# A change to a kernel

A Trainium2 kernel in raw Bass. Each change is traced through the code before it is run; then its result is given, and at the end why.

## The inputs

The reference program's inputs, by name, type and shape:

~~~text
x: float32 [4, 1024, 256]
ctx_768: float32 [4, 77, 192]
mask_BxS2_bk0: bool [4, 77]
g_xattn: float32 [2]
g_ffn: float32 [2]
L0_xattn_ln_x_g: float32 [192]
L0_xattn_ln_x_b: float32 [192]
L0_xattn_ln_l_g: float32 [256]
L0_xattn_ln_l_b: float32 [256]
L0_xattn_qn_g: float32 [64]
L0_xattn_kn_g: float32 [64]
L0_xattn_Wq: float32 [256, 256]
L0_xattn_Wkv: float32 [512, 192]
L0_xattn_Wlkv: float32 [512, 256]
L0_xattn_Wo: float32 [256, 256]
L0_xattn_bo: float32 [256]
L0_ffn_Wr: float32 [256, 64]
L0_ffn_br: float32 [64]
L0_ffn_Wup: float32 [64, 256, 64]
L0_ffn_bup: float32 [64, 64]
L0_ffn_Wgate: float32 [64, 256, 64]
L0_ffn_bgate: float32 [64, 64]
L0_ffn_Wdown: float32 [64, 64, 256]
L0_ffn_bdown: float32 [64, 256]
L1_xattn_Wq: float32 [256, 1024]
L1_xattn_Wk: float32 [192, 1024]
L1_xattn_Wv: float32 [192, 1024]
L1_xattn_Wo: float32 [1024, 256]
L1_xattn_bo: float32 [256]
L1_ffn_clip_x: float32 [1]
L1_ffn_clip_down: float32 [1]
L1_ffn_w_gate: float32 [704, 256]
L1_ffn_w_up: float32 [704, 256]
L1_ffn_w_down: float32 [256, 704]
~~~

## The kernel

This version passes the check below. Parts that the changes do not touch are left out, as marked.

~~~python
from contextlib import ExitStack
import concourse.bass as bass
from concourse import mybir
ALU = mybir.AluOpType
ACT = mybir.ActivationFunctionType
F32 = mybir.dt.float32
F16 = mybir.dt.float16
BF16 = mybir.dt.bfloat16
U32 = mybir.dt.uint32
U8 = mybir.dt.uint8
X = mybir.AxisListType.X
EPS = 1e-5
# ... lines 13 to 21 left out
class Mark:
    def __init__(self, q, index):
        self.q, self.index = q, index
class Queue:
    def __init__(self, sem, behind=0):
        self.sem, self.items, self.behind = sem, [], behind
    def add(self, fn, *after):
        after = flat(after)
        if self.behind and len(self.items) >= self.behind:
            after.append(Mark(self, len(self.items) - self.behind))
        self.items.append((fn, after))
        return Mark(self, len(self.items) - 1)
    def value(self, index):
        return self.counts[index]
class Group:
    def __init__(self, sem):
        self.sem, self.n = sem, 0
# ... lines 39 to 43 left out
        for _, after in q.items:
# ... lines 45 to 53 left out
def play(eng, q):
    seen = {}
    for i, (fn, after) in enumerate(q.items):
        need = {}
        for m in after:
            v = m.q.value(m.index)
            k = id(m.q)
            if v > seen.get(k, 0) and v > need.get(k, (0, None))[0]:
                need[k] = (v, m.q.sem)
        for k, (v, sem) in need.items():
            eng.wait_ge(sem, v)
            seen[k] = v
        ins = fn(eng)
        if i in q.wanted:
            ins.then_inc(q.sem, 1)
class Ring:
    def __init__(self, slots):
        self.slots, self.used, self.at = slots, [[] for _ in slots], -1
    def next(self):
        self.at = (self.at + 1) % len(self.slots)
        return self.slots[self.at], self.used[self.at], self.at
    def free(self, i, *marks):
        self.used[i] = list(marks)
def build(nc, I, out):
    ctx = ExitStack()
    with ctx:
        emit(nc, I, out, ctx)
def emit(nc, I, out, ctx):
# ... lines 82 to 88 stand in the diff
        groups.append(g)
        return g
    def load(g, dst, src, *after, q=None):
        g.n += 1
        def go(e):
            e.dma_start(dst, src).then_inc(g.sem, 16)
        (q or sp).add(go, *after)
        return Mark(g, 0)
    ps = ctx.enter_context(nc.psum_tensor("ps", [128, 8, 512], F32))
    WORDS = 53100
    arena = ctx.enter_context(nc.sbuf_tensor("arena", [128, WORDS], F32))
    def bank(i, n=1):
        return ps[:, i, :] if n == 1 else ps[:, i:i + n, :].rearrange("p b n -> p (b n)")
    class Area:
        def __init__(self, lo, hi):
            self.at, self.hi = lo, hi
        def take(self, shape, dt=F32):
            n = 1
            for s in shape:
                n *= s
            words = n if dt in (F32, U32) else (n + 1) // 2 if dt in (F16, BF16) else (n + 3) // 4
            v = arena[:, self.at:self.at + words]
            self.at += words
            assert self.at <= self.hi, (self.at, self.hi)
            if dt is not F32:
                v = v.bitcast(dt)
            if v.shape[1] != n:
                v = v[:, 0:n]
            if len(shape) > 1:
                names = "abcd"[:len(shape)]
                v = v.rearrange("p (%s) -> p %s" % (" ".join(names), " ".join(names)),
                                **{c: s for c, s in zip(names[1:], shape[1:])})
            return v
    def rep(ap, shape):
        return ap.to_broadcast(shape)
    def mm(o, l, r, start, stop, *after):
        return pe.add(lambda e: e.matmul(o, l, r, start=start, stop=stop, skip_group_check=True), *after)
    def tp(o, i, idt, *after):
        return pe.add(lambda e: e.transpose(o, i, idt), *after)
    def mm3(o, L, R, start, stop, *after):
        pairs = ((0, 0), (0, 1), (1, 0))
        for n, (a, b) in enumerate(pairs):
            m = mm(o, L[a], R[b], start and n == 0, stop and n == 2, *(after if n == 0 else ()))
        return m
    def ts(o, i, s1, s2, o0, o1, *after, q=None):
        if s2 is None:
            return (q or dve).add(lambda e: e.tensor_scalar(o, i, s1, None, o0), *after)
        return (q or dve).add(lambda e: e.tensor_scalar(o, i, s1, s2, o0, o1), *after)
    def tt(o, a, b, op, *after, q=None):
        return (q or dve).add(lambda e: e.tensor_tensor(o, a, b, op), *after)
    def stt(o, a, s, b, o0, o1, *after):
        return dve.add(lambda e: e.scalar_tensor_tensor(out=o, in0=a, scalar=s, in1=b, op0=o0, op1=o1), *after)
    def red(o, i, op, *after, **kw):
        return dve.add(lambda e: e.tensor_reduce(o, i, X, op, **kw), *after)
    def cp(o, i, *after, q=None):
        q = q or dve
        if q is act:
            return act.add(lambda e: e.copy(o, i), *after)
        return q.add(lambda e: e.tensor_copy(o, i), *after)
    def actv(o, i, f, *after, bias=0.0, scale=1.0):
        if f is ACT.Copy:
            return act.add(lambda e: e.activation(o, i, f, scale=scale), *after)
        return act.add(lambda e: e.activation(o, i, f, bias=bias, scale=scale), *after)
    def ms(o, v, *after, q=None):
        return (q or pool).add(lambda e: e.memset(o, v), *after)
    def power(o, i, e_ap, *after):
        return tt(o, i, e_ap, ALU.pow, *after, q=pool)
    A = Area(0, WORDS)
    xs = A.take([32, 256])
    ident = A.take([128])
    ones = A.take([128])
    half = A.take([64])
# ... lines 161 to 163 left out
    gat = A.take([8])
    zero = A.take([1])
    BASE = A.at
# ... lines 167 to 172 left out
    m_id = pool.add(lambda e: e.affine_select(out=ident, in_=ident, compare_op=ALU.is_equal, fill=0.0, base=0,
# ... lines 174 to 178 left out
    x_done = [gx[i // 8] for i in range(32)]
    def stats(g, rstd_after=None, folded=False):
        for i in range(4 * g, 4 * g + 4):
            k = i % 4
            s = dve.add(lambda e, i=i, k=k: e.bn_stats(st6[:, k, :], xs[:, i, :]), x_done[i], rstd_after)
            a = dve.add(lambda e, i=i, k=k: e.bn_aggr(mv[:, i, :], st6[:, k, :]), s)
        w = rst[:, 4 * g:4 * g + 4]
        v = mv[:, 4 * g:4 * g + 4, 1]
        if folded:
            m = ts(w, v, 1.0 + EPS, EPS * EPS, ALU.mult, ALU.add, a)
        else:
            m = ts(w, v, EPS, None, ALU.add, None, a)
        return power(w, w, half[:, 0:4], m, m_const)
    busy = [[] for _ in range(8)]
    def claim(*banks):
        return [m for b in banks for m in busy[b]]
    def release(banks, *marks):
        for b in banks:
            busy[b] = list(marks)
    def split(hi, lo, src, *after, q=None, **kw):
        a = cp(hi, src, *after, q=q)
        return a, tt(lo, src, hi, ALU.subtract, a, *after, q=None if q is act else q)
    def turn(xh, XTh, XTl, g, col, banks, rstd, xh_free, xt_free):
        norm = []
        for i in range(4 * g, 4 * g + 4):
            norm.append(ts(xh[:, i % 4, :], xs[:, i, :], mv[:, i, 0:1], rst[:, i:i + 1], ALU.subtract, ALU.mult,
                           rstd, x_done[i], xh_free))
        outs = []
        for k in range(2):
            b = banks[k]
            for t in range(4):
                m = tp(bank(b)[:, 128 * t:128 * t + 128], xh[:, t, 128 * k:128 * k + 128], ident,
                       norm[t], m_id, *(claim(b) if t == 0 else ()))
            h = cp(XTh[:, k, col:col + 512], bank(b), m, xt_free, q=act)
            lo = tt(XTl[:, k, col:col + 512], bank(b), XTh[:, k, col:col + 512], ALU.subtract, h, m, xt_free)
# ... lines 214 to 223 stand in the diff
        bL, bC = L.take([768]), L.take([512])
        WLh, WLl = L.take([2, 768], F16), L.take([2, 768], F16)
        WCh, WCl = L.take([2, 512], F16), L.take([2, 512], F16)
        WOh, WOl = L.take([2, 256], F16), L.take([2, 256], F16)
        cx, cs6, cmv, crs = L.take([4, 192]), L.take([4, 6]), L.take([4, 2]), L.take([4])
        CTh, CTl = L.take([2, 4, 77], F16), L.take([2, 4, 77], F16)
        KC, VC = L.take([4, 4, 128]), L.take([4, 4, 65])
# ... lines 231 to 250 stand in the diff
            load(gw, WL[:, k, 256:768], I["WlkvT"][128 * k:128 * k + 128, :])
            load(gw, WO[:, k, :], I["WoT"][128 * k:128 * k + 128, :])
            n = 128 - 64 * k
            load(gw, WC[0:n, k, :], I["WkvT"][128 * k:128 * k + n, :])
            load(gw, cg[0:n, k:k + 1], I["ln_x_g"][128 * k:128 * k + n].unsqueeze(1))
            load(gw, cb[0:n, k:k + 1], I["ln_x_b"][128 * k:128 * k + n].unsqueeze(1))
            load(gw, lg[:, k:k + 1], I["ln_l_g"][128 * k:128 * k + 128].unsqueeze(1))
            load(gw, lb[:, k:k + 1], I["ln_l_b"][128 * k:128 * k + 128].unsqueeze(1))
            load(gw, g2[64 * k:64 * k + 64, :], I["qn_g"].unsqueeze(1))
            load(gw, kg[64 * k:64 * k + 64, :], I["kn_g"].unsqueeze(1))
        load(gw, boB, I["bo0"].partition_broadcast(128))
        load(gw, mu, I["mask"].rearrange("b j -> (b j)").partition_broadcast(128))
        load(gw, cx[0:77], I["ctx"].rearrange("b j c -> j b c"))
        for b in range(4):
            load(gw, mcu[0:77, b:b + 1], I["mask"][b].unsqueeze(1))
        w = Mark(gw, 0)
        ts(boB, boB, gat[:, 4:5], None, ALU.mult, None, w, m_gate)
        a = cp(mb, mu, w)
        m_mask = ts(mn, mb, -1.0, 1.0, ALU.mult, ALU.add, a)
# ... lines 270 to 278 stand in the diff
        for k, n in ((0, 128), (1, 64)):
            mC = mm(bank(2), rep(cb[0:n, k:k + 1], [n, 128]), WC[0:n, k, :], k == 0, k == 1, w)
        a = cp(bL, bank(0, 2)[:, 0:768], m)
        c = cp(bC, bank(2), mC)
        release([0, 1], a)
        release([2], c)
        m_bias = [a, c]
        m_W = []
        for k in range(2):
            m = ts(WL[:, k, :], WL[:, k, :], lg[:, k:k + 1], None, ALU.mult, None, a)
            m_W += split(WLh[:, k, :], WLl[:, k, :], WL[:, k, :], m)
            n = 128 - 64 * k
# ... lines 291 to 296 stand in the diff
        m = ts(crs[0:77], cmv[0:77, :, 1], EPS, None, ALU.add, None, m)
        r = power(crs[0:77], crs[0:77], half[0:77, 0:4], m, m_const)
        for b in range(4):
            m = ts(cx[0:77, b, :], cx[0:77, b, :], cmv[0:77, b, 0:1], crs[0:77, b:b + 1], ALU.subtract, ALU.mult, r)
            t0 = tp(bank(3)[:, 77 * b:77 * b + 77], cx[0:77, b, 0:128], ident[0:77, 0:77], m, m_id)
            t1 = tp(bank(4)[0:64, 77 * b:77 * b + 77], cx[0:77, b, 128:192], ident[0:77, 0:77])
        m_CT = []
        for k, bk, n, t in ((0, 3, 128, t0), (1, 4, 64, t1)):
            src = bank(bk)[0:n, 0:308]
            h, l = CTh[0:n, k].rearrange("p b j -> p (b j)"), CTl[0:n, k].rearrange("p b j -> p (b j)")
            a = cp(h, src, t, q=act)
# ... lines 308 to 326 left out
        m_KC = []
        for b in range(4):
            kv = KC[0:77, b]
            n = tt(kv[:, :, 0:64], kv[:, :, 0:64], rep(css[0:77, b, :].unsqueeze(2), [77, 4, 64]), ALU.mult, m)
            n = cp(kv[:, :, 64:128], kv[:, :, 0:64], n)
            bk = b % 2
            for h in range(4):
                t = tp(bank(bk)[:, 77 * h:77 * h + 77], kv[:, h, :], ident[0:77, 0:77], n, claim(bk))
            dst, lo = KAc[:, b], KBc[0:64, b]
            src = bank(bk)[:, 0:308].rearrange("p (h j) -> p h j", h=4)
            a = cp(dst, src, t, q=act)
# ... lines 338 to 445 stand in the diff
                lb_ = KB[0:65, h, 128 * c:128 * c + 128] if c < 8 else KBc[0:65, b, h, :]
# ... lines 447 to 462 stand in the diff
                    m = mm(bank(bk)[:, 65 * t:65 * t + 65], P[0:nk_, sl, 128 * t:128 * t + 128], v,
                           c == 0 and t == 0, c == 8 and t == 3, a, m_V, m_VC, m_ones, claim(bk) if c == 0 else ())
# ... lines 465 to 507 stand in the diff
        WD = [M.take([32, 256], F16) for _ in range(2)]
        SEL = M.take([32, 128], F16)
        FS = M.take([4096], F16)
        XT = [[M.take([2, 512], F16) for _ in range(2)] for _ in range(2)]
        stg = M.take([4096])
        STG = [stg[:, 1024 * i:1024 * i + 1024] for i in range(4)]
        stg23 = stg[:, 2048:4096]
        xh = M.take([4, 256])
        wr, WR = M.take([2, 64]), [M.take([2, 64], F16) for _ in range(2)]
        brB, bup, bgt = M.take([64]), M.take([32]), M.take([32])
        bd, BD = M.take([256]), [M.take([256], F16) for _ in range(2)]
# ... lines 519 to 522 left out
        W = Area(work, M.at)
# ... lines 524 to 548 left out
        xh_free, xt_free, lg_free = end, [end, end], end
        for g in range(8):
            r = stats(g)
            o, xh_free = turn(xh, XT[g % 2][0], XT[g % 2][1], g, 0, (0, 1), r, xh_free, xt_free[g % 2])
# ... lines 553 to 592 left out
        for n, (src, hi, lo, key) in enumerate(jobs):
            s = (n + 1) % 4
            st = STG[s] if len(src.shape) == 2 else STG[s].rearrange("p (c d) -> p c d", c=4)
# ... lines 596 to 600 left out
        src = SC
        bufs = [B1, B2]
        nb = 0
# ... lines 604 to 606 left out
        def spread(k):
            nonlocal src, prev, nb
            while k >= 1:
                dst = bufs[nb % 2]
# ... lines 611 to 615 left out
        for lv in range(11):
            k = 1 << lv
            dst = bufs[nb % 2]
# ... lines 619 to 627 left out
        mg = stg23
        a = tt(mg[0:64], src[0:64], swp[0:64][:, ::-1], ALU.min, m, stg_free[2], stg_free[3])
        b_ = tt(mg[64:128], src[64:128], swp[64:128][:, ::-1], ALU.max, m, stg_free[2], stg_free[3])
        prev, src = [a, b_], mg
# ... lines 632 to 654 left out
        for s in range(11):
            T = 2 if s == 0 else 8
# ... lines 657 to 670 left out
        m1 = mm(bank(1)[0:64, 0:64], up64[0:64], eq_, True, True, m_up, claim(1))
        m2 = mm(bank(2)[0:64, 0:1], ones[0:64, 0:64], sc[0:64, 0:1], True, True, claim(2))
# ... lines 673 to 707 left out
        for q in range(4):
# ... lines 709 to 720 left out
            for h in range(2):
# ... lines 722 to 724 left out
                c0 = 2048 * h + 512 * q
# ... lines 726 to 730 left out
        steps = [(g, c) for g in range(8) for c in range(32)]
        hready = {}
        s_free, h_free = [m_FS, m_FS], [m_FS] * 3
        xts = {}
        def widen(s):
# ... lines 736 to 759 left out
            hh = cp(Hh[q], Hf[n], h, h_free[q], q=act)
            hl = tt(Hl[q], Hf[n], Hh[q], ALU.subtract, hh)
            hready[s] = (q, hh, hl)
        def narrow(s):
            g, c = steps[s]
            q, hh, hl = hready[s]
# ... lines 766 to 777 left out
            if c == 31:
                for u in range(2):
# ... lines 780 to 784 left out
                    x_done[i] = x_done[i + 1] = d
            return m
        for s in range(len(steps) + 2):
            if s < len(steps):
                widen(s)
            if s >= 2:
                m = narrow(s - 2)
        return [m, x_done[31], hready[255][1], hready[255][2]]
    def layer1_attention(end):
        L = Area(BASE, WORDS)
        NJ = 1232
# ... lines 796 to 870 stand in the diff
        xts, st = {}, {}
        SL = ((0, 512), (512, 1024), (1024, NJ))
        def score(i):
            nonlocal xh_free
            g, t, b = i // 4, i % 4, i // 8
            X_ = XT[g % 2]
            if t == 0:
                r = stats(g)
                xts[g], xh_free = turn(xh, X_[0], X_[1], g, 0, (6, 7), r, xh_free, xt_free[g % 2])
            bk = 3 * (i % 2)
# ... lines 881 to 887 stand in the diff
        def soften(i):
            bk = 3 * (i % 2)
            q = i % 3
            s3 = bank(bk, 3)[:, 0:NJ].rearrange("p (h j) -> p h j", h=16)
            p3 = P[q].rearrange("p (h j) -> p h j", h=16)
            m = red(sm[q][:, 0:16], s3, ALU.max, st[i], p_free[q])
            a = tt(p3, s3, rep(sm[q][:, 0:16].unsqueeze(2), [128, 16, 77]), ALU.subtract, m)
            release([bk, bk + 1, bk + 2], a)
            st[i] = actv(P[q], P[q], ACT.Exp, a)
        def norm(i):
# ... lines 898 to 902 left out
        def gather(i):
            q, b = i % 3, i // 8
            T = PT[i % 2]
            ev = []
            for c0 in (0, 4, 8):
# ... lines 908 to 912 left out
                pieces = ((128, 0, n),) if c0 < 8 else ((128, 0, 1), (80, 1, 2))
                parts = [(bank(6)[0:rows, 128 * u0:128 * u1].rearrange("p (c t) -> p c t", t=128),
                          T[0][0:rows, c0 + u0:c0 + u1, :], T[1][0:rows, c0 + u0:c0 + u1, :])
                         for rows, u0, u1 in pieces]
                for src, hi, lo in parts:
                    a = cp(hi, src, m, pt_free[i % 2], q=act)
                for src, hi, lo in parts:
                    d = tt(lo, src, hi, ALU.subtract, a)
                release([6], a, d)
                ev += [a, d]
            p_free[q] = m
# ... lines 924 to 930 stand in the diff
            release([7], d)
            x_done[i] = tt(y, y, boB, ALU.add, d)
            return [m, x_done[i], a]
        for i in range(NT + 2):
            if i < NT:
                score(i)
            if 1 <= i <= NT:
                norm(i - 1)
            if i < NT:
                soften(i)
            if i >= 2:
                last = gather(i - 2)
        return last
    def layer1_ffn(end):
        L = Area(BASE, WORDS)
        H = L.take([6, 4096])
        XH = L.take([32, 256])
        WG, WU = L.take([2, 704], BF16), L.take([2, 704], BF16)
# ... lines 949 to 958 left out
        w0 = L.at
        R = Area(BASE, w0)
        wg, wu, wd = R.take([6, 256]), R.take([6, 256]), R.take([2, 704])
        HQ = [L.take([6, 512], BF16) for _ in range(2)]
        gw = group("w3")
        for dst, nm in ((wg, "wgate"), (wu, "wup")):
# ... lines 965 to 972 left out
        for n, src in enumerate((wg, wu)):
# ... lines 974 to 980 left out
        for n, src in enumerate((wg, wu)):
# ... lines 982 to 992 left out
        m_W = []
        for n, (src, dst) in enumerate(((wg, WG), (wu, WU))):
# ... lines 995 to 1012 left out
        m_W = a
# ... lines 1014 to 1034 left out
        for g in range(8):
# ... lines 1036 to 1047 left out
            for c in range(6):
                r_ = 128 if c < 5 else 64
                bg, bu = n % 3, 3 + n % 3
                for k in range(2):
                    m1 = mm(bank(bg)[0:r_], WG[:, k, 128 * c:128 * c + r_], Xq[:, k, :], k == 0, k == 1, o, m_W, claim(bg))
# ... lines 1053 to 1074 left out
        for g in range(8):
# ... lines 1076 to 1083 left out
            b0 = 2 * (g % 3)
# ... lines 1085 to 1098 left out
    end = layer0_attention()
    end = layer0_moe(end)
    end = layer1_attention(end)
    end = layer1_ffn(end)
# ... lines 1103 to 1107 left out
    def _(e):
        play(e, sp)
    @block.tensor
    def _(e):
        play(e, pe)
    @block.vector
    def _(e):
        play(e, dve)
    @block.scalar
    def _(e):
        play(e, act)
    @block.gpsimd
    def _(e):
        play(e, pool)
def kernel(**inputs):
# ... lines 1123 to 1128 left out
    A = {
# ... lines 1130 to 1150 left out
    arrays, I = {}, {}
    for k, a in A.items():
        arrays["in_" + k] = a
        I[k] = nc.dram_tensor("in_" + k, a.shape, mybir.dt.from_np(a.dtype), kind="ExternalInput").ap()
# ... lines 1155 to 1158 left out
~~~

## The check

Each version is built for the chip and then run in the instruction-level simulator with its race detector on. The run must end, and the outputs must be finite and agree with the reference within bounds. A version can fail by a data race, a semaphore race, a deadlock, NaN or inf, wrong values, a read of memory that it has not written, or a refusal by the build. The simulator fills memory that was never written with NaN and refuses most reads of bytes that still belong to an earlier tile.

## Change 1, to the kernel above

~~~diff
--- before.py
+++ after.py
@@ -82,7 +82,7 @@
     def sem(name):
         return ctx.enter_context(nc.semaphore(name))
     pe, sp = Queue(sem("s_pe")), Queue(sem("s_sp"))
-    dve, act, pool = (Queue(sem("s_" + n), 1) for n in ("dve", "act", "pool"))
+    dve, act, pool = (Queue(sem("s_" + n), 1 if n == "pool" else 2) for n in ("dve", "act", "pool"))
     groups = []
     def group(name):
         g = Group(sem("d_" + name))
@@ -214,10 +214,100 @@
             release([b], h, lo)
             outs += [h, lo]
         return outs, m
+    def both(a, na, b, nb):
+        due = 0.0
+        for _ in a:
+            due += nb / na
+            while due >= 1:
+                next(b, None)
+                due -= 1
+        for _ in b:
+            pass
+    def dve_mark():
+        return Mark(dve, len(dve.items) - 1)
+    def act_mark():
+        return Mark(act, len(act.items) - 1)
+    def pe_mark():
+        return Mark(pe, len(pe.items) - 1)
+    MQD = nc.dram_tensor("mq_scratch", [2, 2, 128, 4, 1232], F16).ap()
+    VWD = nc.dram_tensor("vw_scratch", [4, 1232, 256], F32).ap()
+    scratch = []
+    def prepare1(lo, hi, set_free):
+        L = Area(lo, hi)
+        WA, WB, T = L.take([8, 256]), L.take([2, 1024]), L.take([8, 308])
+        cT = L.take([2, 308])
+        s0 = L.at
+        SM = [L.take([4, 616], F16) for _ in range(2)]
+        V_ = Area(s0, hi)
+        SV = [V_.take([4, 256]) for _ in range(2)]
+        free = None
+        gc = group("ctxT")
+        for k, n in ((0, 128), (1, 64)):
+            m_c = load(gc, cT[0:n, k, :], I["ctxT"][128 * k:128 * k + n, :])
+        sfree = [None, None]
+        for phase, (na, nb) in enumerate((("Wq1T", "Wk1"), ("Wo1", "Wv1"))):
+            gw = group("p%d" % phase)
+            load(gw, WA, I[na].rearrange("(c p) d -> p c d", p=128), free)
+            for k, n in ((0, 128), (1, 64)):
+                w = load(gw, WB[0:n, k, :], I[nb][128 * k:128 * k + n, :], free)
+            ev = []
+            for c in range(8):
+                bk = 4 + c % 2
+                for k, n in ((0, 128), (1, 64)):
+                    m = mm(bank(bk)[:, 0:308], WB[0:n, k, 128 * c:128 * c + 128], cT[0:n, k, :], k == 0, k == 1, w, m_c,
+                           claim(bk))
+                a = actv(T[:, c, :], bank(bk)[:, 0:308], ACT.Copy, m, free, scale=1.0 if phase else 0.125)
+                release([bk], a)
+                ev.append(a)
+                yield
+            if phase == 0:
+                gm = [group("mq%d" % i) for i in range(4)]
+                mfree = None
+                for dk in range(2):
+                    for hh in range(2):
+                        for h in range(8 * hh, 8 * hh + 8):
+                            o, c = 64 * (h % 2), h // 2
+                            bk = 6 + h % 2
+                            m = mm(bank(bk)[:, 0:308], WA[o:o + 64, c, 128 * dk:128 * dk + 128], T[o:o + 64, c, :],
+                                   True, True, ev, claim(bk))
+                            src = bank(bk)[:, 0:308].rearrange("p (b j) -> p b j", b=4)
+                            c0 = 77 * (h - 8 * hh)
+                            hi_, lo_ = [SM[n][:, :, c0:c0 + 77] for n in range(2)]
+                            a = cp(hi_, src, m, mfree, q=act)
+                            d = tt(lo_, src, hi_, ALU.subtract, a, mfree)
+                            release([bk], a, d)
+                            yield
+                        for n in range(2):
+                            w = load(gm[2 * dk + hh], MQD[n, dk, :, :, 616 * hh:616 * hh + 616], SM[n], a, d)
+                        mfree = w
+                scratch.append(mfree)
+                free = [m, mfree]
+                for g in gm:
+                    scratch.append(Mark(g, 0))
+                sfree = [mfree, mfree]
+            else:
+                for b in range(4):
+                    for q in range(4):
+                        z = (4 * b + q) % 2
+                        ev2 = []
+                        for h in range(4 * q, 4 * q + 4):
+                            o, c = 64 * (h % 2), h // 2
+                            bk = 6 + h % 2
+                            m = mm(bank(bk)[0:77, 0:256], T[o:o + 64, c, 77 * b:77 * b + 77], WA[o:o + 64, c, :], True, True,
+                                   ev, claim(bk))
+                            a = cp(SV[z][0:77, h - 4 * q, :], bank(bk)[0:77, 0:256], m, sfree[z],
+                                   q=act)
+                            release([bk], a)
+                            yield
+                        g = group("vw%d" % (4 * b + q))
+                        sfree[z] = load(g, VWD[b, 308 * q:308 * q + 308, :].rearrange("(h j) d -> j h d", j=77),
+                                        SV[z][0:77], a)
+                        scratch.append(sfree[z])
+        set_free[1] = [set_free[1], m, scratch[-1], scratch[-2]]
     def layer0_attention():
         L = Area(BASE, WORDS)
         lg, lb, cg, cb = L.take([2]), L.take([2]), L.take([2]), L.take([2])
-        g2, kg, g2b = L.take([1]), L.take([1]), L.take([1])
+        g2, kg = L.take([1]), L.take([1])
         boB = L.take([256])
         mu, mb, mn = L.take([308], U8), L.take([308]), L.take([308])
         mcu, mc = L.take([4], U8), L.take([4])
@@ -231,20 +321,22 @@
         csq, css = L.take([4, 64]), L.take([4, 4])
         KAc, KBc, KM = L.take([4, 4, 77], F16), L.take([4, 4, 77], F16), L.take([4, 77], F16)
         xh = L.take([4, 256])
-        XTh, XTl = L.take([2, 1024], F16), L.take([2, 1024], F16)
-        QN, KN = L.take([8, 4, 129]), L.take([8, 4, 128])
-        SQ, SS = L.take([8, 64]), L.take([8, 8])
-        KA, KB = L.take([4, 1024], F16), L.take([4, 1024], F16)
-        QA, QB = L.take([4, 1024], F16), L.take([4, 1024], F16)
-        V = L.take([8, 4, 65])
-        PP = L.at
-        P = L.take([9, 512])
-        R = Area(PP, L.at)
+        XTh, XTl = L.take([2, 512], F16), L.take([2, 512], F16)
+        QN, KN = L.take([4, 4, 128]), L.take([4, 4, 128])
+        SQ, SS = L.take([8, 64]), L.take([4, 8])
+        id16, MN = L.take([128], F16), L.take([4, 8], F16)
+        P = L.take([4, 512])
+        MX, MC = L.take([4, 8]), L.take([4, 8])
+        RD = [L.take([4]) for _ in range(2)]
+        O = L.take([4, 256])
+        OTh, OTl = L.take([4, 128], F16), L.take([4, 128], F16)
+        SETS = []
+        for _ in range(2):
+            at = L.at
+            S_ = [L.take([4, 1024], F16) for _ in range(4)] + [L.take([8, 4, 65])]
+            SETS.append((at, L.at, S_))
+        R = Area(SETS[0][0], SETS[0][1])
         WL, WC, WO = R.take([2, 768]), R.take([2, 512]), R.take([2, 256])
-        MX, MC = L.take([4, 8]), L.take([4, 8])
-        RD = L.take([4])
-        O = L.take([8, 256])
-        OTh, OTl = L.take([4, 128], F16), L.take([4, 128], F16)
         gw = group("w0")
         for k in range(2):
             load(gw, WL[:, k, 0:256], I["WqT"][128 * k:128 * k + 128, :])
@@ -270,9 +362,8 @@
         a = cp(mc[0:77], mcu[0:77], w)
         m_mc = ts(mc[0:77], mc[0:77], 1.0, 1e30, ALU.subtract, ALU.mult, a)
         a = stt(g2, g2, 0.125, kg, ALU.mult, ALU.mult, w)
-        m = ms(g2b[64:65], 1.0, q=dve)
-        m_g2 = [a, cp(g2b[0:64], g2[0:64], a), m]
-        m_ones = [ms(v, 1.0, q=dve) for v in (KB[64:65], KBc[64:65], V[:, :, :, 64], VC[:, :, :, 64])]
+        m_g2 = a
+        m_i16 = cp(id16, ident, m_id)
         for k in range(2):
             for n0, n1, bk in ((0, 512, 0), (512, 768, 1)):
                 m = mm(bank(bk)[:, 0:n1 - n0], rep(lb[:, k:k + 1], [128, 128]), WL[:, k, n0:n1], k == 0, k == 1, w)
@@ -291,6 +382,7 @@
             m = ts(WC[0:n, k, :], WC[0:n, k, :], cg[0:n, k:k + 1], None, ALU.mult, None, c)
             m_W += split(WCh[0:n, k, :], WCl[0:n, k, :], WC[0:n, k, :], m)
             m_W += split(WOh[:, k, :], WOl[:, k, :], WO[:, k, :], w)
+        m_ones = [ms(v, 1.0, m_W, q=dve) for v in (KBc[64:65], VC[:, :, :, 64])]
         for b in range(4):
             m = dve.add(lambda e, b=b: e.bn_stats(cs6[0:77, b, :], cx[0:77, b, :]), w)
             m = dve.add(lambda e, b=b: e.bn_aggr(cmv[0:77, b, :], cs6[0:77, b, :]), m)
@@ -338,108 +430,117 @@
             d = tt(lo, src[0:64], dst[0:64], ALU.subtract, a, t)
             release([bk], a, d)
             m_KC += [a, d]
-        sq_free = xt_free = xh_free = kn_free = qa_free = v_free = qb_free = None
-        p_used = [m_W] * 9
-        slot = 0
-        ot_free = None
-        for b in range(4):
-            xt = []
-            rs = [stats(2 * b + g, folded=True) for g in range(2)]
-            for g in range(2):
-                o, xh_free = turn(xh, XTh, XTl, 2 * b + g, 512 * g, (0, 1), rs[g], xh_free, xt_free)
-                xt.append(o)
-            last = []
-            for i in range(8):
-                bk = (0, 2, 4)[i % 3]
-                for k in range(2):
-                    L_ = (XTh[:, k, 128 * i:128 * i + 128], XTl[:, k, 128 * i:128 * i + 128])
-                    for n, (n0, n1) in enumerate(((0, 512), (512, 768))):
-                        m = mm3(bank(bk + n)[:, 0:n1 - n0], L_, (WLh[:, k, n0:n1], WLl[:, k, n0:n1]), k == 0, k == 1,
-                                xt[i // 4], m_W, claim(bk, bk + 1))
-                p4 = bank(bk)[:, 0:256].rearrange("p (h d) -> p h d", h=4)
-                b4 = bL[:, 0:256].rearrange("p (h d) -> p h d", h=4)
-                d1 = tt(QN[:, i, :, 0:64], p4, b4, ALU.add, m, m_bias, qb_free)
-                p4 = bank(bk)[:, 256:512].rearrange("p (h d) -> p h d", h=4)
-                b4 = bL[:, 256:512].rearrange("p (h d) -> p h d", h=4)
-                d2 = tt(KN[:, i, :, 0:64], p4, b4, ALU.add, m, kn_free)
-                p4 = bank(bk + 1)[:, 0:256].rearrange("p (h d) -> p h d", h=4)
-                b4 = bL[:, 512:768].rearrange("p (h d) -> p h d", h=4)
-                d3 = tt(V[:, i, :, 0:64], p4, b4, ALU.add, m, v_free, m_ones)
-                release([bk, bk + 1], d2, d3)
-                s1 = actv(SQ[:, 0:4, :], QN[:, i, :, 0:64], ACT.Square, d1, sq_free)
-                s2 = actv(SQ[:, 4:8, :], KN[:, i, :, 0:64], ACT.Square, d2, sq_free)
-                sq_free = red(SS[:, i, :], SQ, ALU.add, s1, s2)
-            xt_free, m_V = m, d3
-            m = ts(SS, SS, 1.0 / 64, 1e-16, ALU.mult, ALU.max, sq_free)
-            sf = SS.rearrange("p i h -> p (i h)")
-            m = power(sf, sf, half, m)
-            k4 = KN[:, :, :, 0:64]
-            nk = tt(k4, k4, rep(SS[:, :, 4:8].unsqueeze(3), [128, 8, 4, 64]), ALU.mult, m)
-            nq = tt(QN[:, :, :, 0:64], QN[:, :, :, 0:64], rep(SS[:, :, 0:4].unsqueeze(3), [128, 8, 4, 64]), ALU.mult, m)
-            nk = cp(KN[:, :, :, 64:128], k4, nk, kn_free, q=pool)
-            nq = cp(QN[:, :, :, 64:128], QN[:, :, :, 0:64], nq, qb_free, q=pool)
-            m_K, m_Q = [[] for _ in range(4)], [[] for _ in range(4)]
-            n = 0
-            for h in range(4):
-                for which in range(2):
-                    for tg in range(2):
-                        bk = n % 6
-                        n += 1
+        st = {"sq": None, "xt": None, "xh": None, "kn": None, "ot": None, "n": 0}
+        set_free = [m_W, m_W]
+        p_used = [[], [], [], []]
+        F = {}
+        def front(b):
+            KA, KB, QA, QB, V = SETS[b % 2][2]
+            free = set_free[b % 2]
+            m_K, m_Q, m_V = [[] for _ in range(4)], [[] for _ in range(4)], None
+            if b < 2:
+                m_ones.append(ms(KB[64:65], 1.0, free, q=dve))
+                m_ones.append(ms(V[:, :, :, 64], 1.0, free, q=dve))
+            for tg in range(2):
+                r = stats(2 * b + tg, folded=True)
+                xt, st["xh"] = turn(xh, XTh, XTl, 2 * b + tg, 0, (0, 1), r, st["xh"], st["xt"])
+                yield
+                for t in range(4):
+                    i = 4 * tg + t
+                    bk = (0, 2)[i % 2]
+                    for k in range(2):
+                        L_ = (XTh[:, k, 128 * t:128 * t + 128], XTl[:, k, 128 * t:128 * t + 128])
+                        for n, (n0, n1) in enumerate(((0, 512), (512, 768))):
+                            m = mm3(bank(bk + n)[:, 0:n1 - n0], L_, (WLh[:, k, n0:n1], WLl[:, k, n0:n1]), k == 0, k == 1,
+                                    xt, m_W, claim(bk, bk + 1))
+                    st["xt"] = m
+                    yield
+                    def quad(bk_, c0):
+                        return (bank(bk_)[:, c0:c0 + 256].rearrange("p (h d) -> p h d", h=4))
+                    b4 = bL.rearrange("p (w h d) -> p w h d", w=3, h=4)
+                    d1 = tt(QN[:, t, :, 0:64], quad(bk, 0), b4[:, 0], ALU.add, m, m_bias, st["kn"])
+                    d2 = tt(KN[:, t, :, 0:64], quad(bk, 256), b4[:, 1], ALU.add, m, st["kn"])
+                    m_V = tt(V[:, i, :, 0:64], quad(bk + 1, 0), b4[:, 2], ALU.add, m, free, m_ones)
+                    release([bk, bk + 1], m_V)
+                    s1 = actv(SQ[:, 0:4, :], QN[:, t, :, 0:64], ACT.Square, d1, st["sq"])
+                    s2 = actv(SQ[:, 4:8, :], KN[:, t, :, 0:64], ACT.Square, d2, st["sq"])
+                    st["sq"] = red(SS[:, t, :], SQ, ALU.add, s1, s2)
+                    yield
+                m = ts(SS, SS, 1.0 / 64, 1e-16, ALU.mult, ALU.max, st["sq"])
+                sf = SS.rearrange("p i h -> p (i h)")
+                m = power(sf, sf, half[:, 0:32], m)
+                nk = tt(KN[:, :, :, 0:64], KN[:, :, :, 0:64], rep(SS[:, :, 4:8].unsqueeze(3), [128, 4, 4, 64]), ALU.mult, m)
+                nq = tt(QN[:, :, :, 0:64], QN[:, :, :, 0:64], rep(SS[:, :, 0:4].unsqueeze(3), [128, 4, 4, 64]), ALU.mult, m)
+                nk = cp(KN[:, :, :, 64:128], KN[:, :, :, 0:64], nk, st["kn"], q=pool)
+                nq = cp(QN[:, :, :, 64:128], QN[:, :, :, 0:64], nq, st["kn"], q=pool)
+                yield
+                c0 = 512 * tg
+                for h in range(4):
+                    for which in range(2):
+                        bk = st["n"] % 4
+                        st["n"] += 1
                         for t in range(4):
-                            i = 4 * tg + t
-                            src = KN[:, i, h, :] if which == 0 else QN[:, i, h, 0:128]
-                            m = tp(bank(bk)[:, 128 * t:128 * t + 128], src, ident,
-                                   nk, nq, claim(bk))
-                        c0 = 512 * tg
+                            m = tp(bank(bk)[:, 128 * t:128 * t + 128], (QN if which else KN)[:, t, h, :], ident,
+                                   nq if which else nk, claim(bk))
+                        st["kn"] = m
                         if which == 0:
-                            a = cp(KA[:, h, c0:c0 + 512], bank(bk), m, qa_free, q=act)
+                            a = cp(KA[:, h, c0:c0 + 512], bank(bk), m, free, q=act)
                             d = tt(KB[0:64, h, c0:c0 + 512], bank(bk)[0:64], KA[0:64, h, c0:c0 + 512], ALU.subtract,
-                                   a, m, qa_free)
+                                   a, free)
                             m_K[h] += [a, d]
-                            kn_free = m
                         else:
-                            a = actv(QA[:, h, c0:c0 + 512], bank(bk), ACT.Copy, m, m_g2, qa_free, scale=g2)
+                            a = actv(QA[:, h, c0:c0 + 512], bank(bk), ACT.Copy, m, m_g2, free, scale=g2)
                             d = stt(QA[64:128, h, c0:c0 + 512], bank(bk)[64:128], g2[64:128], QA[64:128, h, c0:c0 + 512],
-                                    ALU.mult, ALU.subtract, a, m, m_g2)
+                                    ALU.mult, ALU.subtract, a)
                             m_Q[h] += [a, d]
                         release([bk], a, d)
+                        yield
             m_QB = []
+            km_free = None
             for h in range(4):
-                a = tt(KM[0:64, h, :], KAc[0:64, b, h, :], mb[0:64, 77 * b:77 * b + 77], ALU.mult, m_KC, m_mask, qa_free)
+                a = tt(KM[0:64, h, :], KAc[0:64, b, h, :], mb[0:64, 77 * b:77 * b + 77], ALU.mult, m_KC, m_mask)
                 m_km = stt(KM[0:64, h, :], mn[0:64, 77 * b:77 * b + 77], KA[0:64, h, 0:1], KM[0:64, h, :],
                            ALU.mult, ALU.add, a, m_K[h])
+                c = cp(QB[0:64, h, :], QA[0:64, h, :], m_Q[h], free)
                 for i in range(8):
-                    bk = 2 + 2 * (i % 2)
+                    bk = 2 * (i % 2)
                     for n in range(2):
                         m = mm(bank(bk + n), QA[0:64, h, 128 * i:128 * i + 128], KA[0:64, h, 512 * n:512 * n + 512],
                                True, True, m_K[h], m_Q[h], claim(bk, bk + 1))
                     d = red(MX[:, h, i:i + 1], bank(bk, 2), ALU.max, m)
                     release([bk, bk + 1], d)
+                    yield
                 for tg in range(2):
                     for t in range(4):
                         i = 4 * tg + t
-                        m = mm(bank(tg)[:, 77 * t:77 * t + 77], QA[0:64, h, 128 * i:128 * i + 128], KM[0:64, h, :],
-                               True, True, m_km, claim(tg))
-                    e = red(MC[:, h, 4 * tg:4 * tg + 4], bank(tg)[:, 0:308].rearrange("p (t j) -> p t j", t=4),
+                        m = mm(bank(2 * tg)[:, 77 * t:77 * t + 77], QA[0:64, h, 128 * i:128 * i + 128], KM[0:64, h, :],
+                               True, True, m_km, claim(2 * tg))
+                    e = red(MC[:, h, 4 * tg:4 * tg + 4], bank(2 * tg)[:, 0:308].rearrange("p (t j) -> p t j", t=4),
                             ALU.max, m)
-                    release([tg], e)
+                    release([2 * tg], e)
+                yield
                 e = tt(MX[:, h, :], MX[:, h, :], MC[:, h, :], ALU.max, d, e)
-                e = ts(QN[:, :, h, 128], MX[:, h, :], -1.0, None, ALU.mult, None, e)
+                e = ts(MN[:, h, :], MX[:, h, :], -1.0, None, ALU.mult, None, e)
                 for tg in range(2):
+                    r16 = bank(2 * tg + 1).bitcast(F16)
                     for t in range(4):
-                        m = tp(bank(tg)[0:65, 128 * t:128 * t + 128], QN[:, 4 * tg + t, h, 64:129], ident, e, claim(tg))
-                    a = actv(QB[0:65, h, 512 * tg:512 * tg + 512], bank(tg)[0:65], ACT.Copy, m, m_g2, qa_free,
-                             scale=g2b[0:65])
-                    release([tg], a)
-                    m_QB.append(a)
-            qb_free = m
-            steps = [(h, tg, c) for h in range(4) for tg in range(2) for c in range(9)]
-            live = {}
-            norm = {}
+                        m = tp(r16[64:65, 128 * t:128 * t + 128], MN[:, h, 4 * tg + t:4 * tg + t + 1], id16, e, m_i16,
+                               claim(2 * tg + 1))
+                    a = cp(QB[64:65, h, 512 * tg:512 * tg + 512], r16[64:65, 0:512], m, free, q=act)
+                    release([2 * tg + 1], a)
+                    m_QB.append([a, c])
+                yield
+            F[b] = (m_K, m_Q, m_QB, m_V)
+        def back(b, beside, units):
+            KA, KB, QA, QB, V = SETS[b % 2][2]
+            m_K, m_Q, m_QB, m_V = F[b]
+            steps = [(tg, h, c) for tg in range(2) for h in range(4) for c in range(9)]
+            live, ready = {}, []
+            LAG = 2
             def scores(s):
-                nonlocal slot
-                h, tg, c = steps[s]
-                bk = 2 + s % 4
+                tg, h, c = steps[s]
+                bk = 4 + s % 2
+                sl = s % 4
                 q0 = 512 * tg
                 nk_ = 128 if c < 8 else 77
                 la = KA[:, h, 128 * c:128 * c + 128] if c < 8 else KAc[:, b, h, :]
@@ -447,16 +548,14 @@
                 o = bank(bk)[0:nk_]
                 mm(o, la, QA[:, h, q0:q0 + 512], True, False, m_K[h], m_Q[h], m_KC, claim(bk))
                 m = mm(o, lb_, QB[0:65, h, q0:q0 + 512], False, True, m_QB[2 * h + tg], m_ones)
-                a = actv(P[0:nk_, slot, :], o, ACT.Exp, m, m_mc, p_used[slot],
-                         bias=0.0 if c < 8 else mc[0:77, b:b + 1])
+                a = actv(P[0:nk_, sl, :], o, ACT.Exp, m, m_mc, p_used[sl], bias=0.0 if c < 8 else mc[0:77, b:b + 1])
                 release([bk], a)
-                live[s] = (slot, a)
-                slot = (slot + 1) % 9
+                live[s] = (sl, a)
                 return m
             def gather(s):
-                h, tg, c = steps[s]
+                tg, h, c = steps[s]
                 sl, a = live[s]
-                bk = 6 + (2 * h + tg) % 2
+                bk = 6 + h % 2
                 nk_ = 128 if c < 8 else 77
                 for t in range(4):
                     v = V[:, c, h, :] if c < 8 else VC[0:77, b, h, :]
@@ -465,43 +564,52 @@
                 p_used[sl] = [m]
                 if c == 8:
                     acc = bank(bk)[:, 0:260].rearrange("p (t d) -> p t d", t=4)
-                    r = dve.add(lambda e: e.reciprocal(RD, acc[:, :, 64]), m)
-                    d = tt(O[:, 4 * tg:4 * tg + 4, 64 * h:64 * h + 64], acc[:, :, 0:64],
-                           rep(RD.unsqueeze(2), [128, 4, 64]), ALU.mult, r, ot_free)
-                    release([bk], r, d)
-                    norm[(h, tg)] = d
+                    r = dve.add(lambda e: e.reciprocal(RD[h % 2], acc[:, :, 64]), m)
+                    d = tt(O[:, :, 64 * h:64 * h + 64], acc[:, :, 0:64], rep(RD[h % 2].unsqueeze(2), [128, 4, 64]),
+                           ALU.mult, r, st["ot"])
+                    release([bk], d)
+                    ready.append(d)
+                    if h == 3:
+                        project(tg, ready[-1])
                 return m
-            LAG = 3
+            def project(tg, o_ready):
+                for j in range(2):
+                    for t in range(2):
+                        for k in range(2):
+                            m = tp(bank(4)[:, 128 * (2 * t + k):128 * (2 * t + k) + 128],
+                                   O[:, 2 * j + t, 128 * k:128 * k + 128], ident, o_ready, claim(4))
+                    st["ot"] = m
+                    src = bank(4).rearrange("p (t n) -> p t n", t=4)
+                    a = cp(OTh, src, m, q=act)
+                    d = tt(OTl, src, OTh, ALU.subtract, a, m)
+                    release([4], a, d)
+                    for t in range(2):
+                        for k in range(2):
+                            m = mm3(bank(5)[:, 256 * t:256 * t + 256], (OTh[:, 2 * t + k, :], OTl[:, 2 * t + k, :]),
+                                    (WOh[:, k, :], WOl[:, k, :]), k == 0, k == 1, a, d, claim(5))
+                    i = 8 * b + 4 * tg + 2 * j
+                    y = xs[:, i:i + 2, :]
+                    d = stt(y, bank(5).rearrange("p (t n) -> p t n", t=2), gat[:, 4:5], y, ALU.mult, ALU.add, m)
+                    release([5], d)
+                    x_done[i] = x_done[i + 1] = tt(y, y, rep(boB.unsqueeze(1), [128, 2, 256]), ALU.add, d)
+            done, due = 0, 0.0
             for s in range(len(steps) + LAG):
                 if s < len(steps):
                     ms_ = scores(s)
+                due += units / len(steps)
+                while done < due - 0.5:
+                    next(beside, None)
+                    done += 1
                 if s >= LAG:
                     mg = gather(s - LAG)
-            qa_free, v_free = ms_, mg
-            for j in range(4):
-                tg = j // 2
-                b0, b1 = 0 + 4 * (j % 2), 1 + 4 * (j % 2)
-                for t in range(2):
-                    for k in range(2):
-                        m = tp(bank(b0)[:, 128 * (2 * t + k):128 * (2 * t + k) + 128],
-                               O[:, 2 * j + t, 128 * k:128 * k + 128], ident, norm[(3, tg)], claim(b0))
-                ot_free = m
-                src = bank(b0).rearrange("p (t n) -> p t n", t=4)
-                a = cp(OTh, src, m, (last[-1] if last else None), q=act)
-                d = tt(OTl, src, OTh, ALU.subtract, a, m)
-                release([b0], a, d)
-                for t in range(2):
-                    for k in range(2):
-                        m = mm3(bank(b1)[:, 256 * t:256 * t + 256], (OTh[:, 2 * t + k, :], OTl[:, 2 * t + k, :]),
-                                (WOh[:, k, :], WOl[:, k, :]), k == 0, k == 1, a, d, claim(b1))
-                last.append(m)
-                i = 8 * b + 2 * j
-                y = xs[:, i:i + 2, :]
-                d = stt(y, bank(b1).rearrange("p (t n) -> p t n", t=2), gat[:, 4:5], y, ALU.mult, ALU.add, m)
-                release([b1], d)
-                d = tt(y, y, rep(boB.unsqueeze(1), [128, 2, 256]), ALU.add, d)
-                x_done[i] = x_done[i + 1] = d
-        return [m, a, d, mg]
+            for _ in beside:
+                pass
+            set_free[b % 2] = [mg]
+            return mg
+        both(front(0), 95, prepare1(SETS[1][0], SETS[1][1], set_free), 100)
+        for b in range(4):
+            mg = back(b, front(b + 1) if b < 3 else iter(()), 86)
+        return [mg, x_done[31], x_done[29], dve_mark(), act_mark(), pe_mark()]
     def layer0_moe(end):
         M = Area(BASE, WORDS)
         UP, GT = [[M.take([2, 4096], F16) for _ in range(2)] for _ in range(2)]
@@ -796,75 +904,29 @@
         MQ = [L.take([2, 4, NJ], F16) for _ in range(2)]
         VW = [L.take([4, 10, 256], F16) for _ in range(2)]
         boB = L.take([256])
-        w0 = L.at
-        WqT, Wk, Wv, Wo = L.take([8, 256]), L.take([2, 1024]), L.take([2, 1024]), L.take([8, 256])
-        kT, vT, cT = L.take([8, 308]), L.take([8, 308]), L.take([2, 308])
-        v32, raw = L.take([16, 256]), L.take([10, 256])
-        W = Area(w0, WORDS)
+        raw = L.take([10, 256])
+        W = L
         XT = [[W.take([2, 512], F16) for _ in range(2)] for _ in range(2)]
         xh = W.take([4, 256])
         P = [W.take([NJ]) for _ in range(3)]
         PT = [[W.take([10, 128], F16) for _ in range(2)] for _ in range(2)]
         sm = [W.take([48]) for _ in range(3)]
-        vwd = nc.dram_tensor("vw_scratch", [4, NJ, 256], F32).ap()
-        gw = group("w2")
-        load(gw, WqT, I["Wq1T"].rearrange("(c p) d -> p c d", p=128), end)
-        load(gw, Wo, I["Wo1"].rearrange("(c p) d -> p c d", p=128), end)
-        for k, n in ((0, 128), (1, 64)):
-            load(gw, Wk[0:n, k, :], I["Wk1"][128 * k:128 * k + n, :], end)
-            load(gw, Wv[0:n, k, :], I["Wv1"][128 * k:128 * k + n, :], end)
-            load(gw, cT[0:n, k, :], I["ctxT"][128 * k:128 * k + n, :], end)
-        w = load(gw, boB, I["bo1"].partition_broadcast(128), end)
+        gb = group("w2")
+        w = load(gb, boB, I["bo1"].partition_broadcast(128), end)
         m_bo = ts(boB, boB, gat[:, 5:6], None, ALU.mult, None, w, m_gate)
-        m_kv = []
-        for c in range(8):
-            for n_, (Wx, dst) in enumerate(((Wk, kT), (Wv, vT))):
-                bk = (2 * c + n_) % 4
-                for k, n in ((0, 128), (1, 64)):
-                    m = mm(bank(bk)[:, 0:308], Wx[0:n, k, 128 * c:128 * c + 128], cT[0:n, k, :], k == 0, k == 1, w,
-                           claim(bk))
-                if n_ == 0:
-                    a = actv(dst[:, c, :], bank(bk)[:, 0:308], ACT.Copy, m, end, scale=0.125)
-                else:
-                    a = cp(dst[:, c, :], bank(bk)[:, 0:308], m)
-                release([bk], a)
-                m_kv.append(a)
-        m_MQ = []
-        for h in range(16):
-            o, c = 64 * (h % 2), h // 2
-            for dk in range(2):
-                bk = 4 + (2 * h + dk) % 4
-                m = mm(bank(bk)[:, 0:308], WqT[o:o + 64, c, 128 * dk:128 * dk + 128], kT[o:o + 64, c, :], True, True,
-                       m_kv, claim(bk))
-                src = bank(bk)[:, 0:308].rearrange("p (b j) -> p b j", b=4)
-                hi, lo = [MQ[n][:, dk, :, 77 * h:77 * h + 77] for n in range(2)]
-                a = cp(hi, src, m, q=act)
-                d = tt(lo, src, hi, ALU.subtract, a)
-                release([bk], a, d)
-                m_MQ = [a, d]
-        m_VW = []
-        free = raw_free = None
+        m_MQ, m_VW, free = [], [], None
         for b in range(4):
-            ev = []
-            for h in range(16):
-                o, c = 64 * (h % 2), h // 2
-                bk = h % 4
-                m = mm(bank(bk)[0:77, 0:256], vT[o:o + 64, c, 77 * b:77 * b + 77], Wo[o:o + 64, c, :], True, True, m_kv,
-                       claim(bk))
-                a = cp(v32[0:77, h, :], bank(bk)[0:77, 0:256], m, free, q=act if h % 2 else dve)
-                release([bk], a)
-                ev.append(a)
-            g1 = group("vwo%d" % b)
-            m = load(g1, vwd[b].rearrange("(h j) d -> j h d", j=77), v32[0:77], ev)
-            free = m
-            g2_ = group("vwi%d" % b)
-            load(g2_, raw[:, 0:9, :], vwd[b, 0:1152, :].rearrange("(c p) d -> p c d", p=128), m, raw_free)
-            m = load(g2_, raw[0:80, 9, :], vwd[b, 1152:NJ, :], m, raw_free)
-            m1 = split(VW[0][:, b, 0:9, :], VW[1][:, b, 0:9, :], raw[:, 0:9, :], m, q=pool)
-            m2 = split(VW[0][0:80, b, 9, :], VW[1][0:80, b, 9, :], raw[0:80, 9, :], m, q=pool)
-            raw_free = m2[1]
-            m_VW = [m2[1]]
-        prep = [m_VW[0], m_bo, m_MQ[0], m_MQ[1], ev[-1], ev[-2], free]
+            g1, g2_ = group("mqi%d" % b), group("vwi%d" % b)
+            for n in range(2):
+                for k in range(2):
+                    w = load(g1, MQ[n][:, k, b, :], MQD[n, k, :, b, :], end, scratch)
+            m_MQ.append(w)
+            load(g2_, raw[:, 0:9, :], VWD[b, 0:1152, :].rearrange("(c p) d -> p c d", p=128), end, scratch, free)
+            m = load(g2_, raw[0:80, 9, :], VWD[b, 1152:NJ, :], free)
+            split(VW[0][:, b, 0:9, :], VW[1][:, b, 0:9, :], raw[:, 0:9, :], m, end, q=pool)
+            free = split(VW[0][0:80, b, 9, :], VW[1][0:80, b, 9, :], raw[0:80, 9, :], m, q=pool)[1]
+            m_VW.append(free)
+        prep = [end]
         xh_free, xt_free, p_free = prep, [prep, prep], [prep] * 3
         pt_free = [prep, prep]
         NT = 32
@@ -881,7 +943,7 @@
             for n, (n0, n1) in enumerate(SL):
                 for k in range(2):
                     m = mm3(bank(bk + n)[:, 0:n1 - n0], [X_[q][:, k, 128 * t:128 * t + 128] for q in range(2)],
-                            [MQ[q][:, k, b, n0:n1] for q in range(2)], k == 0, k == 1, xts[g], m_MQ,
+                            [MQ[q][:, k, b, n0:n1] for q in range(2)], k == 0, k == 1, xts[g], m_MQ[b],
                             claim(bk, bk + 1, bk + 2))
             xt_free[g % 2] = m
             st[i] = m
@@ -924,7 +986,7 @@
             for c in range(10):
                 w_ = 128 if c < 9 else 80
                 m = mm3(bank(7)[:, 0:256], [T[z][0:w_, c, :] for z in range(2)], [VW[z][0:w_, b, c, :] for z in range(2)],
-                        c == 0, c == 9, ev, m_VW, claim(7))
+                        c == 0, c == 9, ev, m_VW[b], claim(7))
             pt_free[i % 2] = m
             y = xs[:, i, :]
             d = stt(y, bank(7)[:, 0:256], gat[:, 5:6], y, ALU.mult, ALU.add, m, x_done[i])
~~~

### Trace

1. The hunks, in order.
 - Queues: `behind` becomes 2 for `dve` and `act`; `pool` keeps 1.
 - New helpers `both`, three queue marks, DRAM `MQD`/`VWD`, and generator `prepare1` (banks 4–7, arena of `SETS[1]`).
 - Layer 0 buffers: `g2b` and old `PP` overlay go; `id16`, `MN`, `RD[2]`, two `SETS` appear; `R` now overlays `SETS[0]`.
 - `m_g2`, `m_i16`; `m_ones` moved after the weight splits.
 - The batch loop becomes `front` (banks 0–3) and `back` (scores 4–5, accumulators 6–7, projection 4–5), `P` of 4 slots, `LAG` 2.
 - Layer 1 loads `MQ` and `VW` from DRAM; `m_MQ[b]`, `m_VW[b]` become per-batch.

2. Queue depth. `after.append(Mark(self, len(self.items) - self.behind))` makes item n wait for n-2, so only a pair of neighbours loses its implicit wait. The Trainium skill says the Vector drain does not make a same-engine read-after-write safe, so here each adjacent pair in which the second item reads the first one's result needs a mark.
 - `stats`: `bn_aggr` carries `s`; `ts(w, v, ...)` carries `a`, and older aggregates lie two or more back.
 - `split`: the subtract carries `a`. `KM`: `stt` carries `a`. `MX`: the max carries `d, e`; `MN`'s `ts` carries `e`.
 - `r` then `d` on `RD`: `d` carries `r`. In `project`, the final `tt(y, y, ...)` carries `d`.
 - ACT: `s1`, `s2` write disjoint halves of `SQ`; no printed ACT op reads its neighbour's result.
 Most of the MoE and FFN is left out, so the printed lines decide nothing there. The visible ones (`hl` after `hh`, `soften`'s chain) carry marks.

3. Does `release([bk, bk + 1], m_V)` lose `d1` and `d2`? Each Vector item is wanted by the item two later, so both increment before `m_V` does, and a wait at `m_V`'s value covers all three.

4. Space of the new layer 0. The two sets are 4*2048 + 2080 = 10272 words each. The other printed takes come to about 22,000 words and `BASE` to about 8,600, giving about 51,100 of 53,100; nearer 8 KB spare than none, and the omitted takes are small. In `prepare1`: 2048 + 2048 + 2464 + 616 + 2464 = 9640, inside 10272; `SV` needs 7176 + 2048. `R` needs 1536 + 1024 + 512 = 3072 in `SETS[0]`. Layer 1 sums to about 32,400 above `BASE`. All fit.

5. Overlay of `R` and `SETS[0]`. `front(0)` takes `free = set_free[0]`, which is `m_W`. That holds every split of `WL`, `WC`, `WO`; the bias matmuls' readers precede these through `a` and `c`. Writers in `front`: `KA`, `KB`, `QA`, `V`, the `QB` copies and the `ms` calls all carry `free`, or follow one that does (`d` of `QA` carries `a`).

6. `prepare1` by hand. Phase 0, dk 0, hh 0: heads 0–7 fill `SM` columns 0, 77, ..., 539 up to 616. The stores wait the last `a, d`. `mfree = w` guards the next round through both writers. Group `mq0` has two loads, and `w` is first used after both are added; no late growth of the count. Phase 1: `free = [m, mfree]` gates `WA`, `WB` and `T`; `m` is the last phase 0 matmul, and the skill has matmuls complete in program order. `SV` overlays `SM`: `sfree = [mfree, mfree]`. Trips b,q = 0,0 use z 0; 0,1 z 1; last 3,3 z 1, each guarded by `sfree[z]`.
 At the end, `set_free[1]` gets the last matmul and the last two stores; older stores were waited for when their `SV` slot was refilled. `both` drains `prepare1` before `back(0)`, and generator `front(1)` reads `set_free[1]` at its first `next`. So set 1 is not written early.

7. Small buffers in `front`. `XTh` is now 512 columns per group: `xt_free` is `st["xt"]`, the last matmul of the previous group. `QN`/`KN` writes carry `st["kn"]`, set after each transpose batch, so group 1 waits for group 0's last transpose; transposes wait `nq` or `nk`. `KM` for the same head of the next batch: the earlier `e` reductions waited for the matmuls reading `KM`.

8. The new row transpose. `tp(r16[64:65, ...], MN[:, h, i:i+1], id16, ...)`: [128,1] fp16 to [1,128] fp16 at partition 64, a legal column tile start. The skill says a 2-byte transpose writes pairs and lands correctly where runs are even and 4-byte aligned; each run is 128 elements starting at 256t bytes. Four cover 0:512, which the ACT copy reads at partition 64 into `QB[64:65]`. fp16 rounding of the maximum is shared by all keys of a query and cancels; the old `QB` was fp16 too. `QB[0:64]` is now `QA[0:64]`, the same rounded g2*q. `id16` is waited for by `m_i16`.

9. `back`. Score s uses bank 4 + s%2, slot s%4. At s = 4, slot 0 was read by `gather(0)`, issued in trip 2, so `p_used[0]` is set. 72 is a multiple of 4, so the slots go on in turn, and the next batch's exps wait for the kept `p_used[sl]`. Does an accumulator collide? h = 0..3 gives banks 6, 7, 6, 7; `claim(bk)` at c 0 waits the earlier `d`. `start` only at t 0 clears the bank; t 1–3 then overwrite clear bits, as the skill allows for disjoint columns.
 For tg 0 `project` runs inside `gather(s-2)` after scores s and s-1 were queued; `claim(4)` and `claim(5)` hold their exps, and for tg 1 those of the last two scores. Could `OTh` be overwritten while j = 0's matmuls read it, since the old `last[-1]` is gone? The copy waits `m`, a transpose queued behind those matmuls on the in-order engine. `O` for tg 1 waits `st["ot"]`.

10. Set reuse. `front(2)` runs in `back(1)`, after `back(0)` put `[mg]` in `set_free[0]`; the score matmuls precede `mg` on the tensor queue. `F[b+1]` is assigned by the time `for _ in beside` has drained. All marks point to items already emitted, so no cycle is visible.

11. Layer 1. The `MQ` loads and the first `raw` load carry `end, scratch`; `scratch` holds all four `mq` and sixteen `vw` groups. The second `raw` load omits both, but the SP sequencer has already waited for them. `raw` refill waits `free`, the last pool subtract. The end list of layer 0 marks all three compute queues.

12. Weighing. No fault was followed to a failure. The riskiest new access is the reuse of `SETS[1]` by `front(1)` after the scratch stores, closed by `set_free[1] = [set_free[1], m, scratch[-1], scratch[-2]]`. Remaining doubt lies in the omitted lines under the looser queue depth. The forecast is a pass.

Verdict before the run: it passes the check (chance of passing: 75 in 100).

### Result

The version passed the check.

## Why change 1 passed

A near version failed with a data race:

~~~text
RaceCondition: Single-core race (core 0)
WRITE(arena) without proper synchronization with prior op WRITE(arena) that updates d_p0 to 32, but this WRITE only waited on d_p0 >= 0. The prior op is SDMA packets on HWDGE queue of SP (qSPDynamicHW) engines 0,1,2,3,4,5,6,7,8,9,10,11,12,13,14,15 (#36 on engine 0).
Prior Instruction I-88 :  SP DMACopy out=[dt.float32@arena_set+42867:[[53100, 128], [1, 1024]]] in=[dt.float32@in_Wk1_set:[[1024, 128], [1, 1024]]] queue=qSPDynamicHW mode=Copy oob_is_err=True cce_op=AluOpType.bypass single_packet=False ant_dge_precooked=True  update:S[d_p0]+=16
[cut]
~~~

From that version to this one:

~~~diff
--- before.py
+++ after.py
@@ -384,6 +384,4 @@
             m_W += split(WOh[:, k, :], WOl[:, k, :], WO[:, k, :], w)
         m_ones = [ms(v, 1.0, m_W, q=dve) for v in (KBc[64:65], VC[:, :, :, 64])]
-        for _, _, (KA, KB, QA, QB, V) in SETS:
-            m_ones += [ms(KB[64:65], 1.0, m_W, q=dve), ms(V[:, :, :, 64], 1.0, m_W, q=dve)]
         for b in range(4):
             m = dve.add(lambda e, b=b: e.bn_stats(cs6[0:77, b, :], cx[0:77, b, :]), w)
@@ -441,4 +439,7 @@
             free = set_free[b % 2]
             m_K, m_Q, m_V = [[] for _ in range(4)], [[] for _ in range(4)], None
+            if b < 2:
+                m_ones.append(ms(KB[64:65], 1.0, free, q=dve))
+                m_ones.append(ms(V[:, :, :, 64], 1.0, free, q=dve))
             for tg in range(2):
                 r = stats(2 * b + tg, folded=True)
~~~

The decisive rule comes from the code: `prepare1` borrows `SETS[1]`, so nothing of set 1 may be written before it finishes. The message confirms the overlap. `WB` starts 2048 words into the set (after `WA`), and `KB` starts there too (one 2048-word buffer precedes it). The printed load of `Wk1` lands at arena+42867, so the set starts at 40819 and `KB` starts exactly on `WB`.

The near version issued the set-up memsets of both sets' `KB[64:65]` and `V[:, :, :, 64]` behind `m_W` alone, which orders nothing against `d_p0`. The report shows a write that waited on `d_p0 >= 0` against that load. The second instruction is cut; it is likely the set 1 `KB` memset. The set 1 `V` memset lay over `SM`, not `WB`. Had the `KB` ones come first, the load would have replaced the first half of them, heads 0 and 1 (not run).

Here the memsets sit in `front` under `if b < 2` and carry `free`. For b = 1 that is `set_free[1] = [set_free[1], m, scratch[-1], scratch[-2]]`. `both` drains `prepare1` before `back(0)` starts `front(1)`, so the list is complete when read. For set 0, `m_W` covers the readers of `WL`, `WC` and `WO`.

The trace in hindsight. The forecast was right. Step 6 decided it: `prepare1` is drained and `set_free[1]` filled before `front(1)` reads it; step 5 notes that the `ms` calls carry `free`. A false statement stands in step 11: "marks all three compute queues". There are four: `dve_mark()`, `act_mark()` and `pe_mark()` are listed, `pool` is not. The recounts 10272, 9640, 72 and 32,400 hold, and the message puts the end of the sets at 51091, matching step 4. Step 3 and the group waits of step 6 rest partly on left-out counting lines, and step 4 on omitted takes. The pass settles for the simulator the doubt about the looser queue depth in the omitted lines; it says nothing about the chip.

To carry over. When a change lends a buffer set to a preparation stage, check that even constant fills of that set, such as rows of ones, wait for the borrower's last reads and stores, not merely for the earlier set-up work.
